# A change to a kernel

A Trainium2 kernel in raw Bass for eight cores. Each change is traced through the code before it is run; then its result is given, and at the end why.

## The inputs

From the reference program:

~~~python
kernel_name = 'mk_recurrent_d1_jaxref_2048_2eecd5'
~~~

The reference program's inputs, by name, type and shape, before any split over the cores:

~~~text
L0_attn_x: float32 [8, 2048, 2048]
L0_attn_cache_k: float32 [2, 4096, 4, 1, 128]
L0_attn_cache_v: float32 [2, 4096, 4, 1, 128]
L0_attn_wqkv: float32 [3072, 2048]
L0_attn_wo: float32 [2048, 2048]
L0_attn_norm_w: float32 [2048]
L0_ffn_w_gate: float32 [8192, 2048]
L0_ffn_w_up: float32 [8192, 2048]
L0_ffn_w_down: float32 [2048, 8192]
L0_ffn_ln_weight: float32 [8192]
~~~

## The kernel

This version passes the check below. Parts that the changes do not touch are left out, as marked.

~~~python
from contextlib import ExitStack
import numpy as np
import ml_dtypes
import concourse.bass as bass
import concourse.mybir as mybir
from concourse.bass_utils import run_bass_kernel_spmd
F32 = mybir.dt.float32
BF16 = mybir.dt.bfloat16
I16 = mybir.dt.int16
F16 = mybir.dt.float16
F8 = mybir.dt.float8e4
ALU = mybir.AluOpType
# ... lines 13 to 15 left out
S = 2048
D = 2048
# ... lines 18 to 21 left out
NKV = 4
NT = S // 128
NF = D // 128
# ... lines 25 to 35 left out
HPI2 = float(np.float32(np.pi / 2 - np.float64(np.float32(np.pi / 2))))
SINMAX = 3.141592502593994
# ... lines 38 to 44 stand in the diff
           ("A", 3), ("V", 3), ("B", 3), ("C", 3), ("X", 3)]
    start = {4 + 3 * k: 4 + k for k in range(6)} | {24 + 5 * k: 10 + k for k in range(6)}
    k = 0
    for i in range(3, len(UNITS) + 3):
        if i < len(UNITS):
            seq.append(("mm", i))
        for back, what in ((3, "C"), (3, "X"), (2, "B"), (1, "V"), (0, "A")):
# ... lines 52 to 63 left out
def att_schedule(k):
    seq = [("sc", 0)]
    slots = {0: [("onA", 0)], 1: [("onB", 0), ("onA", 1)], 2: [("ot", 0), ("onB", 1), ("onA", 2)],
             3: [("ot", 1), ("onB", 2), ("onA", 3)], 4: [("ot", 2), ("onB", 3)], 5: [("ot", 3)]}
    many = (1, 1, 1, 2, 1, 1, 2, 1, 1, 2, 1, 2)
    for hh in range(4 * NH):
        qb, h = divmod(hh, NH)
        if hh + 1 < 4 * NH:
            seq.append(("sc", hh + 1))
        if qb > 0:
# ... lines 74 to 80 stand in the diff
                    k += 1
        seq.append(("pv", hh))
    seq += [("piece", i) for i in range(k, 128)]
# ... lines 84 to 90 stand in the diff
ATT = att_schedule(NPQ)
# ... lines 92 to 106 stand in the diff
def unit_evictions(i):
    return sum(UNITS[n][1] < 5 for n in range(i + 1)), sum(UNITS[n][1] == 5 for n in range(i + 1))
# ... lines 109 to 115 left out
def quad_pieces(q):
# ... lines 117 to 120 left out
    elif 56 <= q < 120:
# ... lines 122 to 127 left out
PNO = {p: n for n, p in enumerate(PIECES)}
# ... lines 129 to 134 stand in the diff
        self.n = 0
class Chain:
    def __init__(self, eng, own):
        self.eng, self.own, self.last = eng, own, None
    def wait(self):
        if self.last is not None:
            self.eng.wait_ge(self.last.h, self.last.n)
    def done(self, inst, sem=None):
        sem = sem or self.own
        inst.then_inc(sem.h, 1)
        sem.n += 1
# ... lines 146 to 153 stand in the diff
    "dsum dtot dtm dwsc d8 d8_st0 d8_st1 "
    "hvar hrr hsp dw_in0 dw_in1 dw_in2 dw_in3 dw_in4 dw_in5 dw_in6 dw_in7 dw_in8 hr_in hb htm htev dm gsil "
# ... lines 156 to 164 stand in the diff
HS, SG0, D8, CI, SB, LNW, SG1 = 28672, 31744, 92288, 194688, 198784, 204928, 206976
DWO = [f * 2048 for f in range(14)] + [XA[i // 7] + (i % 7) * 2048 for i in range(50)]
HF, HR, HI, HB, XR, SA, GO = 153728, WP, 194688, 186496, 198784, 202880, 204928
ARENA = 208064
EARLY = 204928
def build_program():
    nc = bass.Bass("TRN2", target_bir_lowering=False)
    def dram(name, shape, dt, kind):
        return nc.dram_tensor(name, shape, dt, kind=kind).ap()
# ... lines 174 to 179 left out
    normw_d = dram("normw", [1, D], F32, "ExternalInput")
    lnw_d = dram("lnw", [1, DI], F32, "ExternalInput")
# ... lines 182 to 184 left out
    tpos_np = (ii[:, None] + 128 * np.arange(NT)[None, :]).astype(np.float32)
    ident_d = nc.inline_tensor(np.eye(128, dtype=ml_dtypes.bfloat16), "identc").ap()
    neg_d = nc.inline_tensor(neg_np, "negc").ap()
# ... lines 188 to 195 stand in the diff
    def small(name, cols, dt=F32):
        return nc.alloc_sbuf_tensor(name, [128, cols], dt).ap()
    ident = small("ident", 128, BF16)
    onesq = small("onesq", 128)
    names = "c_ax c_ag c_au o_ssq o_r o_ax o_sp o_t1 o_t2 h_ss h_mx h_r h_ax h_sp h_t1 h_t2 h_ad".split()
    stat = {n: small(n, NT) for n in names}
    o_inv = small("o_inv", 4)
    hss = small("hss", NT * NB)
# ... lines 204 to 207 left out
    def st(name, i):
        return stat[name][:, i:i + 1]
    arena = nc.alloc_sbuf_tensor("arena", [128, ARENA // 2], BF16)
    places = {}
    def at(name, off, cols, dt):
        key = (name, off, cols)
        if key not in places:
            a = arena.ap()[:, off // 2:off // 2 + cols * (4 if dt == F32 else 1 if dt == F8 else 2) // 2]
            places[key] = a if dt == BF16 else a.bitcast(dt)
        return places[key]
# ... lines 218 to 225 left out
    def vdst(t):
        return at("v", VT + t * 1032, 516, BF16).rearrange("p (g n) -> p g n", n=129)[:, :, 0:128]
# ... lines 228 to 231 left out
    def fp(k):
        return at("fp", FP[k % 4], 1024, F32)
    def xt(t):
# ... lines 235 to 244 stand in the diff
        return at("ob", OB + (qb % 2) * 16384 + j * 4096, n, BF16)
    def xa(p, i, f=0, n=128):
        return at("xa", XA[p] + i * 2048 + f * 256, n, BF16 if i < 3 else F16)
    def wb(nb, i, f=0, n=512):
        return at("wb", WB[nb % 2] + i * 4096 + f * 512, n, F8)
    def hs(k):
        return at("hs", HS + (k % 3) * 1024, 512, BF16)
    def sb(i):
        return at("sb", SB + i * 2048, 512, F32)
    def unit(k):
        q, i = divmod(k, 2)
# ... lines 256 to 258 left out
    banks = [nc.alloc_psum_tensor(f"bank{i}", [128, 512], F32) if i >= 4 else None for i in range(8)]
# ... lines 260 to 272 stand in the diff
    def psrc(p):
        if p[0] == "w":
            _, nb, j, r = p
            return (wg_d, wu_d)[r % 2][nb][:, ((r // 2) * 4 + j) * 1024:((r // 2) * 4 + j + 1) * 1024]
        return wd_d[p[1] // 2][:, (p[1] % 2) * 1024:(p[1] % 2 + 1) * 1024]
    def sync_program(e, s):
# ... lines 279 to 281 left out
            e.dma_start(wp(k), wsrc(k)).then_inc(s[f"pc_in{k % 2}"].h, 16)
# ... lines 283 to 289 stand in the diff
                e.wait_ge(s["ci"].h, cis)
                if sums:
# ... lines 292 to 300 stand in the diff
                        dw_d[:, f0:f1, :]).then_inc(s[f"dw_in{g}"].h, 16)
        load_x(0)
        load_x(1)
        e.dma_start(ident, ident_d).then_inc(s["c_ident"].h, 16)
        e.dma_start(freq, bass.AP(freq_d.tensor, 0, [[0, 128], [1, 64]])).then_inc(s["c_freq"].h, 16)
        e.dma_start(tpos, tpos_d).then_inc(s["c_tpos"].h, 16)
# ... lines 307 to 341 stand in the diff
                k = item[1] // 4
                e.wait_ge(s["scm"].h, fills_before(4 * k + 4))
                load_q(k + 3)
            elif item[0] == "piece":
# ... lines 346 to 348 left out
                    load_piece(item[1] + 2)
# ... lines 350 to 355 stand in the diff
                e.wait_ge(s["woe"].h, wo_n + 1)
# ... lines 357 to 363 stand in the diff
                        load_xa(p)
            elif item[0] == "first" and item[1] + 4 < 16:
# ... lines 366 to 368 left out
        e.wait_ge(s["wom"].h, 64)
# ... lines 370 to 396 left out
        for i in range(3):
            e.wait_ge(s[f"h_st{i}"].h, (NB * NT - i + 2) // 3 * 16)
        for i in range(4):
            e.wait_ge(s[f"sa_st{i}"].h, 16 * 16)
        e.wait_ge(s["ci"].h, len(CNO))
        e.wait_ge(s["hsq"].h, NB * NT)
# ... lines 403 to 409 left out
        for i in range(2):
            e.wait_ge(s[f"out_st{i}"].h, NT * 2 * 16)
# ... lines 412 to 415 left out
    def finish(e, s, t):
        for n in range(4):
# ... lines 418 to 428 left out
            if k == NT * 4 - 1:
                for z in (k - 1, k):
                    e.wait_ge(s["osum"].h, z + 1)
                    e.dma_start(out_d[t * 128:(t + 1) * 128, (z % 4) * 512:(z % 4 + 1) * 512],
# ... lines 433 to 439 stand in the diff
                            wqkvT_d[hf * 1024:(hf + 1) * 1024, COLS[m]:COLS[m] + 512].rearrange(
                                "(c p) n -> p c n", p=128)).then_inc(s[f"wq_in{k % 2}"].h, 16)
# ... lines 442 to 463 stand in the diff
                            woT_d[hf * 1024:(hf + 1) * 1024, o * 512:(o + 1) * 512].rearrange(
# ... lines 465 to 467 left out
        def load_lnw(nb):
            if nb >= 2:
                e.wait_ge(s["hln"].h, (nb - 1) * NT)
# ... lines 471 to 477 left out
        for q in range(1, NQD - 7):
# ... lines 479 to 485 left out
            if p % 2 == 0:
# ... lines 487 to 489 left out
                differ("t1", nb, j, 3, 5, 0)
            else:
                e.wait_ge(s["t1"].h, 4 * nb + j + 1)
# ... lines 493 to 496 left out
                    differ("t4", nb, 3, 6, 1, 4)
# ... lines 498 to 545 stand in the diff
            if item[0] == "sc":
# ... lines 547 to 558 stand in the diff
                        dst = (n % 2) * 2 + half
                        if cc < 0:
                            mm = e.matmul(bank(dst), kT(g, c), qT, start=True, stop=True)
                        else:
                            e.matmul(bank(dst, cc * 128, 512 - cc * 128), kT(g, c), qT[:, cc * 128:512],
                                     start=True, stop=True)
                            mm = e.matmul(bank(dst, cc * 128, 128), ident, neg, start=False, stop=True,
                                          skip_group_check=True)
                    mm.then_inc(s["scm"].h, 1)
            elif item[0] == "pv":
                hh = item[1]
                qb, h = divmod(hh, NH)
# ... lines 571 to 576 stand in the diff
                        last = 4 * qb + j
                        for c in range(last + 1):
# ... lines 579 to 602 stand in the diff
                                  at("wo", WO + (k % 2) * 16384 + f * 1024, 512, BF16),
                                  start=(f == 0), stop=(f == NF - 1))
                mm.then_inc(s["wom"].h, 1)
                wo_n += 1
                if wo_n == 48:
                    e.wait_ge(s["wsum"].h, 1)
# ... lines 609 to 615 stand in the diff
                mm = e.matmul(bank(dst), xa(p, a, f), wb(nb, b, f), start=(start and f == 0), stop=(f == 7),
                              skip_group_check=not start)
            mm.then_inc(s["prod"].h, 1)
        for q in range(NQD + 1):
            nb, p = divmod(q, 8)
            x, y, w = q % 2, 2 + q % 2, 4 + q % 2
            if q < NQD:
                if nb == 0:
                    e.wait_ge(s[f"xa_in{p}"].h, 48)
# ... lines 625 to 640 left out
            if q < NQD:
# ... lines 642 to 645 left out
                if p == 0:
                    e.wait_ge(s["t1"].h, 4 * (nb + 1))
# ... lines 648 to 654 left out
            if q == 55:
                e.wait_ge(s["dtot"].h, 1)
                e.matmul(bank(6, 0, 1), onesq, wtot[:, 2:3], start=True, stop=True).then_inc(s["dtm"].h, 1)
        e.wait_ge(s["si1"].h, NQD)
        e.wait_ge(s["si0"].h, NQD)
        e.wait_ge(s["hprod"].h, NB * NT)
        e.wait_ge(s["hsq"].h, NB * NT)
        e.wait_ge(s["dwsc"].h, 1)
        def turn(t, b):
# ... lines 664 to 667 left out
            for i in range(8):
                mm = e.transpose(banks[6 + n % 2].ap().bitcast(BF16)[:, i * 128:(i + 1) * 128],
                                 at("hb", HB + ((b // 2) % 2) * 4096 + ((b % 2) * 8 + i) * 256, 128, BF16), ident)
            mm.then_inc(s["htm"].h, 1)
        for b in range(8):
            turn(0, b)
        for t in range(NT):
            e.wait_ge(s["htev"].h, 8 * (t + 1))
            for half in range(2):
                if t > 0:
                    e.wait_ge(s["gsil"].h, (t - 1) * 4 + half * 2 + 2)
                for f in range(NI):
                    if t == 0 and half == 0 and f in (0, 14, 21, 28, 35, 42, 49, 56, 63):
                        e.wait_ge(s[f"dw_in{max(f // 7 - 1, 0)}"].h, 16)
                    for n in range(2):
                        mm = e.matmul(bank(half * 2 + n), at("hf", HF + (t % 2) * 16384 + f * 256, 128, BF16),
# ... lines 684 to 686 left out
                mm.then_inc(s["dm"].h, 1)
    def vector_program(v, s):
# ... lines 689 to 698 left out
        def tables():
# ... lines 700 to 708 left out
            for half in range(2):
# ... lines 710 to 721 left out
                c.done(v.tensor_scalar(r[half], r[half], SINMAX, -SINMAX, ALU.min, ALU.max), s["red"])
            stab = at("st", ST, 2048, F32).rearrange("p (t n) -> p t n", n=128)
# ... lines 724 to 726 left out
        def scale_tables(t):
            ct, stb = at("ct", CT + t * 256, 64, F32), at("st", ST + t * 512, 128, F32)
# ... lines 729 to 740 stand in the diff
                t = item[1]
                v.wait_ge(s[f"x_in{t % 2}"].h, (t // 2 + 1) * 16)
                c.done(v.reduce_max(st("c_max", t), xt(t), axis=AX.X))
                c.done(v.tensor_reduce(st("c_min", t), xt(t), axis=AX.X, op=ALU.min))
            elif what == "V":
                t = item[1]
                m, t1 = st("c_m", t), st("c_t1", t)
                v.wait_ge(s["xs"].h, t + 1)
# ... lines 749 to 757 left out
            elif what == "B":
                t = item[1]
                m, r, t1, t2 = st("c_m", t), st("c_r", t), st("c_t1", t), st("c_t2", t)
                v.wait_ge(s["rr"].h, t + 1)
# ... lines 762 to 771 left out
                c.done(v.tensor_scalar(st("c_sp", t), t2, 127.0, r, ALU.mult, ALU.mult))
                c.wait()
                c.done(v.tensor_scalar(st("c_bp", t), m, st("c_sp", t), -1.0, ALU.mult, ALU.mult), s["spb"])
                ax = st("c_ax", t)
                c.done(v.tensor_single_scalar(ax, t1, INV127, ALU.mult))
                if t > 0:
                    scale_tables(t)
# ... lines 779 to 791 stand in the diff
                if m == 5:
                    continue
                n = unit_evictions(i)[0]
                t2 = at("rt2", RT, 512, F32)
                t1 = at("rt1", RT + 2048, 512, F32).rearrange("p (h k n) -> p h k n", k=2, n=64)
# ... lines 797 to 829 stand in the diff
            src = at("ci", CI + (n % 2) * 2048, 1024, I16)
            if p[0] == "w":
                _, nb, j, r = p
                if nb >= 2 and j + r == 0:
                    v.wait_ge(s["prod"].h, MADE[("P3", 8 * nb - 9)])
                dst, sem = wb(nb, (0, 5, 1, 2)[r], 2 * j, 1024), s["tern"]
            else:
# ... lines 837 to 839 left out
                dst, sem = at("d8", D8 + (i % 2) * 1024, 1024, F8), s["d8"]
            c.wait()
            c.done(v.tensor_scalar(dst, src, 1.0, -1.0, ALU.min, ALU.max, saturate=False), sem)
# ... lines 843 to 846 left out
        def sums(p):
            a11, a12, a22 = (xa(p, i, 0, 1024) for i in range(3))
            s1, s2, s3, s4 = (xa(p, i, 0, 1024) for i in range(3, 7))
            a21 = at("a21", XA[p] + 6 * 2048, 1024, BF16)
            v.wait_ge(s[f"xa_in{p}"].h, 48)
            c.done(v.tensor_tensor(s1, a21, a22, ALU.add), s["asum"])
            c.done(v.tensor_tensor(s3, a11, a21, ALU.subtract), s["asum"])
            c.wait()
# ... lines 855 to 862 stand in the diff
            if what == "pv":
                hh = item[1]
                qb, h = divmod(hh, NH)
                for jp in range(2):
                    inv = o_inv[:, 2 * jp:2 * jp + 2]
                    b = bank(4 + jp)
                    v.wait_ge(s["pvm"].h, 2 * hh + jp + 1)
                    c.wait()
                    c.done(v.reciprocal(inv, bass.AP(b.tensor, b.offset + 128, [b.ap[0], [129, 2]])))
                    dst = ob(qb, 2 * jp, 4096).rearrange("p (j n) -> p j n", n=2048)[:, :, h * 128:(h + 1) * 128]
# ... lines 873 to 876 left out
            elif what == "piece" and item[1] % 2:
                k = item[1]
                v.wait_ge(s["pc_in1"].h, (k // 2 + 1) * 16)
                c.done(v.reduce_sum(wacc[:, k:k + 1], wp(k), axis=AX.X, apply_absolute_value=True), s["pcv"])
            elif what == "onA":
                _, qb, j = item
# ... lines 883 to 885 left out
                v.wait_ge(s["osq"].h, n + 1)
# ... lines 887 to 891 left out
            elif what == "onB":
                _, qb, j = item
                n = qb * 4 + j
                r, t1, t2 = st("o_r", n), st("o_t1", n), st("o_t2", n)
                v.wait_ge(s["orr"].h, n + 1)
                small_rsqrt(r, t2, t1)
                c.wait()
                c.done(v.tensor_scalar(t1, st("o_sp", n), r, 1e-5, ALU.mult, ALU.max))
                c.wait()
                c.done(v.tensor_single_scalar(st("o_ax", n), t1, INV127, ALU.mult))
                c.done(v.reciprocal(t2, t1))
                c.wait()
# ... lines 904 to 919 stand in the diff
                if r == 1:
                    differ("t1", 0, j, 3, 5, 0)
                elif r == 3:
# ... lines 923 to 925 left out
            elif what == "sums":
                sums(item[1])
            elif what == "wo":
                _, qb, o, j = item
                v.wait_ge(s["wom"].h, wo_n + 1)
# ... lines 931 to 937 stand in the diff
                        sem, count = summed(k)
                        v.wait_ge(s[sem].h, count)
                    c.done(v.reduce_sum(wtot[:, 0:2], wacc.rearrange("p (w n) -> p w n", n=64), axis=AX.X), s["wsum"])
                    v.wait_ge(s["wtm"].h, 1)
                    c.wait()
                    c.done(v.tensor_scalar(wsc[:, 0:2], bank(6, 0, 2), 1.0 / NEL, 1e-5, ALU.mult, ALU.max))
# ... lines 944 to 966 left out
        v.wait_ge(s["wom"].h, 64)
# ... lines 968 to 1012 left out
        r, t1, t2 = stat["h_r"], stat["h_t1"], stat["h_t2"]
# ... lines 1014 to 1062 left out
        for t in range(NT):
# ... lines 1064 to 1070 left out
            if t + 1 < NT:
                for q in range(2, 4):
                    quantize(t + 1, q)
                    turned(t + 1, 2 * q)
# ... lines 1075 to 1081 stand in the diff
            a.wait_ge(s[f"pc_in{k % 2}"].h, (k // 2 + 1) * 16)
            c.done(a.activation(wp(k), wp(k), ACT.Abs, accum_out=wacc[:, k:k + 1]), s["pc"])
        def round_piece(p):
            n, k = PNO[p], CNO[p]
            a.wait_ge(s[f"fp_in{n % 4}"].h, (n // 4 + 1) * 16)
            if k >= 2:
                prior = [x for x, z in CNO.items() if z < k - 1]
                nw = sum(x[0] == "w" for x in prior)
                a.wait_ge(s["tern"].h, nw)
                if k - 1 - nw:
                    a.wait_ge(s["d8"].h, k - 1 - nw)
            sc = wsc[:, 5:6] if p[0] == "d" else wsc[:, 2 + p[3] % 2:3 + p[3] % 2]
            c.done(a.activation(at("ci", CI + (k % 2) * 2048, 1024, I16), fp(n), ACT.Copy, scale=sc), s["ci"])
        def sum_down(p):
            n = PNO[p]
            a.wait_ge(s[f"fp_in{n % 4}"].h, (n // 4 + 1) * 16)
            c.done(a.activation(fp(n), fp(n), ACT.Abs, accum_out=dacc[:, p[1]:p[1] + 1]), s["dsum"])
        for item in QKV:
            what = item[0]
            if what == "A":
                t = item[1]
                a.wait_ge(s[f"x_in{t % 2}"].h, (t // 2 + 1) * 16)
                if t > 0:
                    a.wait_ge(s["xb"].h, t)
# ... lines 1106 to 1108 left out
            elif what == "V":
                t = item[1]
                a.wait_ge(s["var"].h, t + 1)
# ... lines 1112 to 1114 left out
            elif what == "tab":
                for half in range(2):
                    a.wait_ge(s["red"].h, half + 1)
                    src = at("ared", TMP + 6144 + half * 4096, 1024, F32)
                    if half == 0:
                        dst = at("st", ST, 2048, F32).rearrange("p (t n) -> p t n", n=128)[:, :, 0:64]
                        src = src.rearrange("p (t n) -> p t n", n=64)
                    else:
                        dst = at("ctall", CT, 1024, F32)
                    c.done(a.activation(dst, src, ACT.Sin), s["sin"])
            elif what == "B":
                t = item[1]
                a.wait_ge(s["spb"].h, t + 1)
                c.wait()
                c.done(a.activation(at("xi", XI, 2048, I16), xt(t), ACT.Identity, bias=st("c_bp", t),
                                    scale=st("c_sp", t)), s["xi"])
            elif what == "rope":
                i = item[1]
                t, m = UNITS[i]
# ... lines 1134 to 1148 stand in the diff
                hh = item[1]
                qb, h = divmod(hh, NH)
                if hh >= 2:
                    a.wait_ge(s["pvm"].h, 2 * (hh - 1))
                for fill in range(2 * qb + 2):
                    n = fills_before(hh) + fill
                    a.wait_ge(s["scm"].h, n + 1)
# ... lines 1156 to 1171 left out
            elif what == "onA":
                _, qb, j = item
                n = qb * 4 + j
                a.wait_ge(s["pve"].h, 32 * (qb + 1))
                c.wait()
                c.done(a.activation(at("sq", SQ, D, BF16), ob(qb, j), ACT.Square, accum_out=st("o_ssq", n)), s["osq"])
                a.wait_ge(s["ovar"].h, n + 1)
# ... lines 1179 to 1191 left out
        def silu(i, q, src):
            c.done(a.activation(at("sg", (SG0, SG1)[i], 512, BF16), src, ACT.Silu,
                                scale=st("c_ag", 2 * (q % 8) + i)), s[f"si{i}"])
# ... lines 1195 to 1202 left out
        a.wait_ge(s["wom"].h, 64)
# ... lines 1204 to 1278 left out
~~~

## The check

Each version is built for the chip and then run in the instruction-level simulator with its race detector on. The run must end, and the outputs must be finite and agree with the reference within bounds. A version can fail by a data race, a semaphore race, a deadlock, NaN or inf, wrong values, a read of memory that it has not written, or a refusal by the build. The simulator fills memory that was never written with NaN and refuses most reads of bytes that still belong to an earlier tile.

## Change 1, to the kernel above

~~~diff
--- before.py
+++ after.py
@@ -38,7 +38,13 @@
 NEL = float(D * DI)
 GROUPS = ((0, 1, 2, 3), (4, 5, 6, 7, 8, 9), (10, 11, 12, 13, 14, 15))
 GROUP_OF = {t: g for g, ts in enumerate(GROUPS) for t in ts}
-UNITS = [(t, m) for ts in GROUPS for m in range(6) for t in ts]
+MORDER = ((0, 1, 2, 3, 4, 5), (4, 5, 0, 1, 2, 3), (2, 3, 0, 1, 4, 5))
+UNITS = [(t, m) for ts, ms in zip(GROUPS, MORDER) for m in ms for t in ts]
+WLOADS = [(g, m) for g in range(3) for m in MORDER[g][0 if g == 0 else 2:]]
+WLOAD = {(g, m): max(i for i, (z, n) in enumerate(WLOADS) if n == m and z <= g) for g in range(3) for m in range(6)}
+OORDER = ((0, 1, 2, 3), (2, 3, 0, 1), (0, 1, 2, 3), (2, 3, 0, 1))
+OLOADS = [(qb, o) for qb in range(4) for o in OORDER[qb][0 if qb == 0 else 2:]]
+OLOAD = {(qb, o): max(i for i, (z, n) in enumerate(OLOADS) if n == o and z <= qb) for qb in range(4) for o in range(4)}
 def qkv_schedule():
     seq = [("A", 0), ("V", 0), ("B", 0), ("C", 0), ("X", 0), ("mm", 0), ("A", 1), ("V", 1), ("tab",),
            ("B", 1), ("C", 1), ("X", 1), ("mm", 1), ("A", 2), ("V", 2), ("B", 2), ("C", 2), ("X", 2), ("mm", 2),
@@ -74,7 +80,7 @@
             seq += [(what, qb - 1, j) for what, j in slots.get(h, [])]
             if h >= 4:
                 first = sum(many[:h - 4])
-                seq += [("wo", qb - 1, n // 4, n % 4) for n in range(first, first + many[h - 4])]
+                seq += [("wo", qb - 1, OORDER[qb - 1][n // 4], n % 4) for n in range(first, first + many[h - 4])]
             for _ in range(2):
                 if k < 128:
                     seq.append(("piece", k))
@@ -84,7 +90,7 @@
     seq += [("onA", 3, 0), ("onA", 3, 1), ("onB", 3, 0), ("ot", 3, 0), ("onA", 3, 2), ("onB", 3, 1), ("ot", 3, 1),
             ("onA", 3, 3), ("onB", 3, 2), ("ot", 3, 2), ("onB", 3, 3), ("ot", 3, 3)]
     for n in range(16):
-        seq += [("wo", 3, n // 4, n % 4), ("first", n)]
+        seq += [("wo", 3, OORDER[3][n // 4], n % 4), ("first", n)]
     seq += [("sums", p) for p in range(4)]
     return seq
 QKV, NPQ = qkv_schedule()
@@ -92,15 +98,6 @@
 def summed(k):
     odd = sum(i % 2 for i in range(NPQ, k + 1))
     return ("pcv", odd) if k >= NPQ and k % 2 else ("pc", k + 1 - odd)
-BATCH = {}
-for _item in QKV + ATT:
-    if _item[0] in ("X", "ot"):
-        for _half in range(2):
-            BATCH[_item + (_half,)] = len(BATCH)
-    elif _item[0] == "tp":
-        BATCH[_item] = len(BATCH)
-NBATCH = len(BATCH)
-NBATCH_QKV = sum(k[0] in ("X", "tp") for k in BATCH)
 def fills_before(hh):
     qb, h = divmod(hh, NH)
     return sum(NH * (2 * b + 2) for b in range(qb)) + h * (2 * qb + 2)
@@ -129,6 +126,9 @@
 CNO = {p: n for n, p in enumerate(p for p in PIECES if p[0] != "s")}
 def pieces_done(n):
     return sum(p[0] != "s" for p in PIECES[:n]), sum(p[0] == "s" for p in PIECES[:n])
+def stored(g, i):
+    last = unit_evictions(max(n for n, (t, m) in enumerate(UNITS) if GROUP_OF[t] == g))[0]
+    return sum(n % 8 == i for n in range(1, last + 1))
 class Sem:
     def __init__(self, handle):
         self.h = handle
@@ -146,8 +146,9 @@
         self.last = sem
 SEMS = (
     "dve act c_ident c_neg c_norm c_freq c_tpos red sin tab vset "
-    "x_in0 x_in1 xs var rr spb xi xb tmm tev xf_st wq_in0 wq_in1 mm evq evv rot qs_st0 qs_st1 "
-    "pc_in0 pc_in1 pc pcv qh_in0 qh_in1 qh_in2 scm ex pvm pve osq ovar orr oxi oq wo_in0 wo_in1 wom woe "
+    "x_in0 x_in1 xs var rr spb xi xb xT0 xT1 xq_st0 xq_st1 wq_in0 wq_in1 mm evq evv rot kT_in "
+    "rq_st0 rq_st1 rq_st2 rq_st3 rq_st4 rq_st5 rq_st6 rq_st7 "
+    "pc_in0 pc_in1 pc pcv qh_in0 qh_in1 qh_in2 scm ex pvm pve osq ovar orr oxi oq oT0 oT1 wo_in0 wo_in1 wom woe "
     "sa_st0 sa_st1 sa_st2 sa_st3 wsum wtm wsc "
     "xa_in0 xa_in1 xa_in2 xa_in3 xa_in4 xa_in5 xa_in6 xa_in7 asum fp_in0 fp_in1 fp_in2 fp_in3 ci tern t1 t2 t3 t4 "
     "prod cp1 cp2 cp3 si0 si1 g0 u1 u0 hprod hsq hln h_st0 h_st1 h_st2 lnw_in0 lnw_in1 "
@@ -156,9 +157,10 @@
     "xr_in0 xr_in1 sa_in0 sa_in1 osum out_st0 out_st1"
 ).split()
 KT, VT, WP = 0, 16384, 32896
-XF, WQ, XT, XI, XB, QS, RT, RQ, CT, ST = 49280, 114816, 147584, 163968, 168064, 172160, 184448, 188544, 191616, 195712
+XF, WQ, XT, XI, XB, RQ, RT, CT, ST = 49280, 114816, 147584, 163968, 168064, 176256, 184448, 191616, 195712
 TMP = 131200
-PR, QH, OB, QOF, WO, OI, QO, SQ, SAS, NRM = 49280, 82048, 94336, 127104, 143488, 176256, 180352, 184448, 188544, 200704
+QH, PR, OB, QOF, WO, OI, SQ, SAS, NRM = 49280, 61568, 94336, 127104, 143488, 176256, 184448, 188544, 200704
+QO = [180352, 192640]
 XA = [49280 + p * 14336 for p in range(3)] + [94336 + p * 14336 for p in range(5)]
 WB = [0, 166016]
 FP = [WP, WP + 4096, WP + 8192, WP + 12288]
@@ -188,8 +190,8 @@
     freq_d = nc.inline_tensor(freq_np, "freqc").ap()
     tpos_d = nc.inline_tensor(tpos_np, "tposc").ap()
     out_d = dram("out", [S, D], F32, "ExternalOutput")
-    xf_d = dram("xf", [NT, 128, D], BF16, "Internal")
-    qT_d = dram("qT", [4, 128, 4, S], BF16, "Internal")
+    xq_d = dram("xq", [S, D], BF16, "Internal")
+    qk_d = dram("qk", [S, 2560], BF16, "Internal")
     sA_d = dram("sA", [S, D], BF16, "Internal")
     h_d = dram("h", [NT, 128, DI], BF16, "Internal")
     dw_d = dram("dw", [128, NI, D], F8, "Internal")
@@ -235,10 +237,12 @@
         return at("xt", XT + (t % 2) * 8192, 2048, F32)
     def xf(t, f):
         return at("xf", XF + t * 4096 + f * 256, 128, BF16)
+    def xb(t):
+        return at("xbt", XB + (t % 2) * 4096, 2048, BF16)
     def wq(k, f):
         return at("wq", WQ + (k % 2) * 16384 + f * 1024, 512, BF16)
     def rq(i):
-        return at("rq", RQ + (i % 3) * 1024, 512, BF16)
+        return at("rq", RQ + (i % 8) * 1024, 512, BF16)
     def prob(hh, c, c0, n):
         return at("pr", PR + (hh % 2) * 16384 + c * 1024 + c0 * 2, n, BF16)
     def ob(qb, j, n=2048):
@@ -260,13 +264,9 @@
     quad = nc.alloc_psum_tensor("quad", [128, 2048], F32)
     def bank(i, c0=0, n=512):
         return banks[i].ap()[:, c0:c0 + n] if i >= 4 else quad.ap()[:, i * 512 + c0:i * 512 + c0 + n]
-    def tbank(b):
-        i = 6 + b % 2 if b < NBATCH_QKV else 7
-        return banks[i].ap().bitcast(BF16)
     def swapped(b):
         return bass.AP(b.tensor, b.offset + 64, [b.ap[0], [128, 4], [-64, 2], [1, 64]])
     COLS = [0, 512, 1024, 1536, 2048, 2560]
-    GM = [(g, m) for g in range(3) for m in range(6)]
     def wsrc(k):
         w, i = divmod(k, 64)
         return (wg_d, wu_d)[w][i // 4][:, (i % 4) * 2048:(i % 4 + 1) * 2048]
@@ -283,7 +283,14 @@
         def load_q(k):
             qb, hg = divmod(k, 4)
             dst = at("qh", QH + (k % 3) * 4096, 2048, BF16).rearrange("p (h n) -> p h n", n=512)
-            e.dma_start(dst, qT_d[hg][:, :, qb * 512:(qb + 1) * 512]).then_inc(s[f"qh_in{k % 3}"].h, 16)
+            e.dma_start_transpose(dst, qk_d[qb * 512:(qb + 1) * 512, hg * 512:(hg + 1) * 512]).then_inc(
+                s[f"qh_in{k % 3}"].h, 16)
+        def load_k(g):
+            for i in range(8):
+                e.wait_ge(s[f"rq_st{i}"].h, stored(g, i) * 16)
+            t0, t1 = GROUPS[g][0], GROUPS[g][-1] + 1
+            dst = at("kTall", KT, NKV * S, BF16).rearrange("p (h n) -> p h n", n=S)[:, :, t0 * 128:t1 * 128]
+            e.dma_start_transpose(dst, qk_d[t0 * 128:t1 * 128, 2048:2560]).then_inc(s["kT_in"].h, 16)
         def load_fp(n):
             if n >= 4:
                 cis, sums = pieces_done(n - 3)
@@ -292,9 +299,10 @@
                     e.wait_ge(s["dsum"].h, sums)
             e.dma_start(fp(n), psrc(PIECES[n])).then_inc(s[f"fp_in{n % 4}"].h, 16)
         def load_xa(p):
-            for dst, src in ((xa(p, 0, 0, 2048), xf_d[2 * p]), (xa(p, 2, 0, 1024), xf_d[2 * p + 1][:, 1024:2048]),
-                             (at("a21", XA[p] + 6 * 2048, 1024, BF16), xf_d[2 * p + 1][:, 0:1024])):
-                e.dma_start(dst, src).then_inc(s[f"xa_in{p}"].h, 16)
+            r0, r1, r2 = 256 * p, 256 * p + 128, 256 * p + 256
+            for dst, src in ((xa(p, 0, 0, 2048), xq_d[r0:r1, :]), (xa(p, 2, 0, 1024), xq_d[r1:r2, 1024:2048]),
+                             (at("a21", XA[p] + 6 * 2048, 1024, BF16), xq_d[r1:r2, 0:1024])):
+                e.dma_start_transpose(dst.rearrange("p (f n) -> p f n", n=128), src).then_inc(s[f"xa_in{p}"].h, 16)
         def load_dw(g):
             f0, f1 = (0, 14) if g == 0 else (7 * g + 7, min(7 * g + 14, NI))
             e.dma_start(at("dwg", DWO[f0], (f1 - f0) * D, F8).rearrange("p (f n) -> p f n", n=D),
@@ -307,35 +315,35 @@
         e.dma_start(neg, neg_d).then_inc(s["c_neg"].h, 16)
         load_piece(0)
         load_piece(1)
-        stores = 0
         for item in QKV:
             if item[0] == "B" and item[1] + 2 < NT:
                 e.wait_ge(s["xi"].h, item[1] + 1)
                 load_x(item[1] + 2)
             elif item[0] == "X":
                 t = item[1]
-                e.wait_ge(s["tev"].h, BATCH[item + (1,)] + 1)
-                e.dma_start(xf_d[t], at("xft", XF + t * 4096, 2048, BF16)).then_inc(s["xf_st"].h, 16)
+                e.wait_ge(s["xb"].h, t + 1)
+                e.dma_start_transpose(at("xft", XF + t * 4096, 2048, BF16).rearrange("p (f n) -> p f n", n=128),
+                                      xb(t)).then_inc(s[f"xT{t % 2}"].h, 16)
+                e.dma_start(xq_d[t * 128:(t + 1) * 128, :], xb(t)).then_inc(s[f"xq_st{t % 2}"].h, 16)
             elif item[0] == "tp":
-                t, m = UNITS[item[1]]
-                ts = GROUPS[GROUP_OF[t]]
-                if m < 4 and t == ts[-1]:
-                    n = len(ts) * 128
-                    e.wait_ge(s["tev"].h, BATCH[item] + 1)
-                    src = at("qs", QS + (stores % 2) * 6144, 4 * n, BF16).rearrange("p (h n) -> p h n", n=n)
-                    e.dma_start(qT_d[m][:, :, ts[0] * 128:ts[0] * 128 + n], src).then_inc(
-                        s[f"qs_st{stores % 2}"].h, 16)
-                    stores += 1
+                i = item[1]
+                t, m = UNITS[i]
+                n = unit_evictions(i)[0]
+                e.wait_ge(s["rot"].h, n)
+                e.dma_start(qk_d[t * 128:(t + 1) * 128, m * 512:(m + 1) * 512], rq(n)).then_inc(
+                    s[f"rq_st{n % 8}"].h, 16)
+                for g in range(2):
+                    if i == 24 + 36 * g + 8:
+                        load_k(g)
+                        if g == 0:
+                            e.wait_ge(s["mm"].h, 24)
+                            for k in range(3):
+                                load_q(k)
             elif item[0] == "piece":
                 sem, count = summed(item[1])
                 e.wait_ge(s[sem].h, count)
                 load_piece(item[1] + 2)
-        for i in range(2):
-            e.wait_ge(s[f"qs_st{i}"].h, 6 * 16)
-        e.wait_ge(s["xf_st"].h, NT * 16)
-        e.wait_ge(s["mm"].h, len(UNITS))
-        for k in range(3):
-            load_q(k)
+        load_k(2)
         wo_n = 0
         for item in ATT:
             if item[0] == "pv" and item[1] % 4 == 3 and item[1] // 4 + 3 < 16:
@@ -350,6 +358,16 @@
                 elif item[1] == 127:
                     for n in range(4):
                         load_fp(n)
+            elif item[0] == "ot":
+                _, qb, j = item
+                n = qb * 4 + j
+                e.wait_ge(s["oq"].h, n + 1)
+                if j == 0:
+                    e.wait_ge(s["mm"].h, len(UNITS))
+                    if qb > 0:
+                        e.wait_ge(s["wom"].h, 16 * qb)
+                e.dma_start_transpose(at("qoft", QOF + j * 4096, 2048, BF16).rearrange("p (f n) -> p f n", n=128),
+                                      at("qot", QO[n % 2], D, BF16)).then_inc(s[f"oT{n % 2}"].h, 16)
             elif item[0] == "wo":
                 _, qb, o, j = item
                 t = qb * 4 + j
@@ -357,7 +375,9 @@
                 e.dma_start(sA_d[t * 128:(t + 1) * 128, o * 512:(o + 1) * 512],
                             at("sas", SAS + (wo_n % 4) * 1024, 512, BF16)).then_inc(s[f"sa_st{wo_n % 4}"].h, 16)
                 wo_n += 1
-                if item[1:] == (3, 0, 0):
+                if wo_n == 49:
+                    for i in range(2):
+                        e.wait_ge(s[f"xq_st{i}"].h, NT // 2 * 16)
                     e.wait_ge(s["pvm"].h, 128)
                     e.wait_ge(s["pve"].h, 128)
                     for p in range(4):
@@ -433,7 +453,7 @@
                                 at("xr", XR + (z % 2) * 2048, 512, F32)).then_inc(s[f"out_st{z % 2}"].h, 16)
     def gpsimd_program(e, s):
         def load_wq(k):
-            m = GM[k][1]
+            m = WLOADS[k][1]
             dst = at("wqb", WQ + (k % 2) * 16384, NF * 512, BF16).rearrange("p (c n) -> p c n", n=512)
             for hf in range(2):
                 e.dma_start(dst[:, hf * 8:hf * 8 + 8, :],
@@ -442,22 +462,16 @@
         load_wq(0)
         e.wait_ge(s["tab"].h, 1)
         load_wq(1)
-        done = 0
-        for k in range(2, len(GM)):
-            done += len(GROUPS[GM[k - 2][0]])
-            e.wait_ge(s["mm"].h, done)
+        for k in range(2, len(WLOADS)):
+            e.wait_ge(s["mm"].h, max(i for i, (t, m) in enumerate(UNITS) if WLOAD[GROUP_OF[t], m] == k - 2) + 1)
             load_wq(k)
         e.wait_ge(s["mm"].h, len(UNITS))
-        for i in range(2):
-            e.wait_ge(s[f"qs_st{i}"].h, 6 * 16)
-        e.wait_ge(s["tmm"].h, NBATCH_QKV)
-        e.wait_ge(s["tev"].h, NBATCH_QKV)
+        e.wait_ge(s["evq"].h, unit_evictions(len(UNITS) - 1)[0])
         e.dma_start(at("nrm", NRM, D, BF16), bass.AP(normw_d.tensor, 0, [[0, 128], [1, D]])).then_inc(
             s["c_norm"].h, 16)
-        for k in range(16):
+        for k, (qb, o) in enumerate(OLOADS):
             if k >= 2:
-                e.wait_ge(s["wom"].h, 4 * (k - 1))
-            o = k % 4
+                e.wait_ge(s["wom"].h, max(16 * z + 4 * OORDER[z].index(n) for z, n in OLOAD if OLOAD[z, n] == k - 2) + 4)
             dst = at("wob", WO + (k % 2) * 16384, NF * 512, BF16).rearrange("p (c n) -> p c n", n=512)
             for hf in range(2):
                 e.dma_start(dst[:, hf * 8:hf * 8 + 8, :],
@@ -498,48 +512,24 @@
             if p == 4 and nb >= 2:
                 load_lnw(nb)
     def tensor_program(e, s):
-        def batch(b, srcs):
-            if b < NBATCH_QKV:
-                if b >= 2:
-                    e.wait_ge(s["tev"].h, b - 1)
+        def evicted(i):
+            nq, nv = unit_evictions(i)
+            if UNITS[i][1] < 5:
+                e.wait_ge(s["evq"].h, nq)
             else:
-                e.wait_ge(s["tev"].h, b)
-            for i, src in enumerate(srcs):
-                mm = e.transpose(tbank(b)[:, i * 128:(i + 1) * 128], src, ident)
-            mm.then_inc(s["tmm"].h, 1)
-        e.wait_ge(s["c_ident"].h, 16)
-        k = 0
+                e.wait_ge(s["evv"].h, nv)
         for item in QKV:
-            if item[0] == "X":
-                t = item[1]
-                e.wait_ge(s["xb"].h, t + 1)
-                for half in range(2):
-                    batch(BATCH[item + (half,)],
-                          [at("xb", XB + (half * 8 + i) * 256, 128, BF16) for i in range(8)])
-            elif item[0] == "mm":
+            if item[0] == "mm":
                 i = item[1]
                 t, m = UNITS[i]
-                g = GROUP_OF[t]
-                k = g * 6 + m
+                k = WLOAD[GROUP_OF[t], m]
                 e.wait_ge(s[f"wq_in{k % 2}"].h, (k // 2 + 1) * 32)
-                e.wait_ge(s["tev"].h, BATCH[("X", t, 1)] + 1)
-                if i >= 6:
-                    nq, nv = unit_evictions(i - 6)
-                    if UNITS[i - 6][1] < 5:
-                        e.wait_ge(s["evq"].h, nq)
-                    else:
-                        e.wait_ge(s["evv"].h, nv)
+                e.wait_ge(s[f"xT{t % 2}"].h, (t // 2 + 1) * 16)
+                if i >= 8:
+                    evicted(i - 8)
                 for f in range(NF):
-                    mm = e.matmul(bank(i % 6), xf(t, f), wq(k, f), start=(f == 0), stop=(f == NF - 1))
+                    mm = e.matmul(bank(i % 8), xf(t, f), wq(k, f), start=(f == 0), stop=(f == NF - 1))
                 mm.then_inc(s["mm"].h, 1)
-            elif item[0] == "tp":
-                i = item[1]
-                e.wait_ge(s["rot"].h, unit_evictions(i)[0])
-                batch(BATCH[item], [rq(unit_evictions(i)[0])[:, r * 128:(r + 1) * 128] for r in range(4)])
-        e.wait_ge(s["tev"].h, NBATCH_QKV)
-        nq, nv = unit_evictions(len(UNITS) - 1)
-        e.wait_ge(s["evq"].h, nq)
-        e.wait_ge(s["evv"].h, nv)
         e.wait_ge(s["c_neg"].h, 16)
         wo_n = 0
         for item in ATT:
@@ -547,12 +537,17 @@
                 hh = item[1]
                 qb, h = divmod(hh, NH)
                 g, k = h // 4, hh // 4
+                if h == 0:
+                    e.wait_ge(s["kT_in"].h, (1, 2, 3, 3)[qb] * 16)
                 e.wait_ge(s[f"qh_in{k % 3}"].h, (k // 3 + 1) * 16)
                 qT = at("qh", QH + (k % 3) * 4096 + (h % 4) * 1024, 512, BF16)
                 for fill in range(2 * qb + 2):
                     n = fills_before(hh) + fill
                     if n >= 2:
                         e.wait_ge(s["ex"].h, n - 1)
+                    else:
+                        evicted(88 + 2 * n)
+                        evicted(89 + 2 * n)
                     for half in range(2):
                         c = fill * 2 + half
                         cc = c - 4 * qb
@@ -571,6 +566,8 @@
                 g = h // 4
                 e.wait_ge(s["ex"].h, fills_before(hh + 1))
                 for jp in range(2):
+                    if hh == 0:
+                        evicted(92 + jp)
                     if hh > 0:
                         e.wait_ge(s["pve"].h, 2 * (hh - 1) + jp + 1)
                     for j in (2 * jp, 2 * jp + 1):
@@ -579,24 +576,21 @@
                             mm = e.matmul(bank(4 + jp, (j % 2) * 129, 129), prob(hh, c, j * 128, 128), v129(c, g),
                                           start=(c == 0), stop=(c == last))
                     mm.then_inc(s["pvm"].h, 1)
-            elif item[0] == "ot":
-                _, qb, j = item
-                e.wait_ge(s["oq"].h, qb * 4 + j + 1)
-                for half in range(2):
-                    batch(BATCH[item + (half,)],
-                          [at("qo", QO + (half * 8 + i) * 256, 128, BF16) for i in range(8)])
             elif item[0] == "wo":
                 _, qb, o, j = item
-                k = qb * 4 + o
+                k = OLOAD[qb, o]
+                if wo_n == 0:
+                    evicted(94)
+                    evicted(95)
                 if qb < 3:
-                    if wo_n > 0:
-                        e.wait_ge(s["woe"].h, wo_n)
-                    dst = 6
+                    if wo_n > 1:
+                        e.wait_ge(s["woe"].h, wo_n - 1)
+                    dst = 6 + wo_n % 2
                 else:
                     e.wait_ge(s["woe"].h, max(wo_n - 3, 48))
                     e.wait_ge(s["ex"].h, fills_before(64))
                     dst = wo_n % 4
-                e.wait_ge(s["tev"].h, BATCH[("ot", qb, j, 1)] + 1)
+                e.wait_ge(s[f"oT{j % 2}"].h, (2 * qb + j // 2 + 1) * 16)
                 e.wait_ge(s[f"wo_in{k % 2}"].h, (k // 2 + 1) * 32)
                 for f in range(NF):
                     mm = e.matmul(bank(dst), at("qof", QOF + j * 4096 + f * 256, 128, BF16),
@@ -609,7 +603,6 @@
                     e.wait_ge(s["woe"].h, 48)
                     e.matmul(bank(6, 0, 2), onesq, wtot[:, 0:2], start=True, stop=True).then_inc(s["wtm"].h, 1)
         e.wait_ge(s["woe"].h, 64)
-        e.wait_ge(s["tev"].h, NBATCH)
         def product(name, q, dst, a, b, start):
             nb, p = divmod(q, 8)
             for f in range(8):
@@ -729,12 +722,8 @@
             c.wait()
             c.done(v.tensor_scalar_mul(ct, ct, st("c_ax", t)))
             c.done(v.tensor_scalar_mul(stb, stb, st("c_ax", t)))
-        def evict(b, dst, n):
-            v.wait_ge(s["tmm"].h, b + 1)
-            c.done(v.tensor_copy(dst, tbank(b)[:, 0:n]), s["tev"])
         c.done(v.memset(onesq, 1.0))
         c.done(v.memset(at("vall", VT, NT * 516, BF16), 1.0), s["vset"])
-        stores = 0
         for item in QKV:
             what = item[0]
             if what == "A":
@@ -779,13 +768,10 @@
             elif what == "C":
                 t = item[1]
                 v.wait_ge(s["xi"].h, t + 1)
-                if t > 0:
-                    v.wait_ge(s["tmm"].h, BATCH[("X", t - 1, 1)] + 1)
-                c.done(v.tensor_copy(at("xbt", XB, 2048, BF16), at("xi", XI, 2048, I16)), s["xb"])
-            elif what == "X":
-                t = item[1]
-                for half in range(2):
-                    evict(BATCH[item + (half,)], at("xfh", XF + t * 4096 + half * 2048, 1024, BF16), 1024)
+                if t >= 2:
+                    v.wait_ge(s[f"xT{t % 2}"].h, (t // 2) * 16)
+                    v.wait_ge(s[f"xq_st{t % 2}"].h, (t // 2) * 16)
+                c.done(v.tensor_copy(xb(t), at("xi", XI, 2048, I16)), s["xb"])
             elif what == "rope":
                 i = item[1]
                 t, m = UNITS[i]
@@ -797,33 +783,17 @@
                 ct, stb = at("ct", CT + t * 256, 64, F32), at("st", ST + t * 512, 128, F32)
                 v.wait_ge(s["mm"].h, i + 1)
                 c.wait()
-                c.done(v.tensor_tensor(t1, bank(i % 6).rearrange("p (h k n) -> p h k n", k=2, n=64),
+                c.done(v.tensor_tensor(t1, bank(i % 8).rearrange("p (h k n) -> p h k n", k=2, n=64),
                                        bass.AP(ct.tensor, ct.offset, [ct.ap[0], [0, 4], [0, 2], [1, 64]]), ALU.mult))
                 c.done(v.tensor_tensor(t2.rearrange("p (h k n) -> p h k n", k=2, n=64),
-                                       bank(i % 6).rearrange("p (h k n) -> p h k n", k=2, n=64),
+                                       bank(i % 8).rearrange("p (h k n) -> p h k n", k=2, n=64),
                                        bass.AP(stb.tensor, stb.offset, [stb.ap[0], [0, 4], [64, 2], [1, 64]]),
                                        ALU.mult), s["evq"])
-                if n > 3:
-                    v.wait_ge(s["tmm"].h, BATCH[("tp", QROPE[n - 4])] + 1)
+                if n > 8:
+                    v.wait_ge(s[f"rq_st{n % 8}"].h, ((n - 1) // 8) * 16)
                 c.wait()
                 c.done(v.tensor_tensor(rq(n).rearrange("p (h k n) -> p h k n", k=2, n=64), t1, swapped(t2), ALU.add),
                        s["rot"])
-            elif what == "tp":
-                i = item[1]
-                t, m = UNITS[i]
-                ts = GROUPS[GROUP_OF[t]]
-                v.wait_ge(s["tmm"].h, BATCH[item] + 1)
-                src = tbank(BATCH[item])[:, 0:512].rearrange("p (h n) -> p h n", n=128)
-                if m == 4:
-                    dst = at("kTall", KT, NKV * S, BF16).rearrange("p (h n) -> p h n", n=S)[:, :, t * 128:(t + 1) * 128]
-                else:
-                    n = len(ts) * 128
-                    if t == ts[0] and stores >= 2:
-                        v.wait_ge(s[f"qs_st{stores % 2}"].h, (stores // 2) * 16)
-                    dst = at("qs", QS + (stores % 2) * 6144, 4 * n, BF16).rearrange("p (h n) -> p h n", n=n)[
-                        :, :, (t - ts[0]) * 128:(t - ts[0] + 1) * 128]
-                    stores += t == ts[-1]
-                c.done(v.tensor_copy(dst, src), s["tev"])
         def clip(p):
             n = CNO[p]
             v.wait_ge(s["ci"].h, n + 1)
@@ -855,8 +825,9 @@
             c.done(v.tensor_tensor(s2, s1, a11, ALU.subtract), s["asum"])
             c.wait()
             c.done(v.tensor_tensor(s4, a12, s2, ALU.subtract), s["asum"])
-        v.wait_ge(s["xf_st"].h, NT * 16)
         v.wait_ge(s["mm"].h, len(UNITS))
+        for i in range(8):
+            v.wait_ge(s[f"rq_st{i}"].h, 160)
         wo_n = 0
         for item in ATT:
             what = item[0]
@@ -904,16 +875,10 @@
                 c.done(v.tensor_scalar(st("o_sp", n), t2, 127.0, r, ALU.mult, ALU.mult))
                 c.wait()
                 c.done(v.tensor_scalar_mul(at("oi", OI, D, I16), ob(qb, j), st("o_sp", n)))
-                if n > 0:
-                    v.wait_ge(s["tmm"].h, BATCH[("ot", (n - 1) // 4, (n - 1) % 4, 1)] + 1)
-                c.wait()
-                c.done(v.tensor_copy(at("qot", QO, D, BF16), at("oi", OI, D, I16)), s["oq"])
-            elif what == "ot":
-                _, qb, j = item
-                if qb > 0 and j == 0:
-                    v.wait_ge(s["wom"].h, 16 * qb)
-                for half in range(2):
-                    evict(BATCH[item + (half,)], at("qofh", QOF + j * 4096 + half * 2048, 1024, BF16), 1024)
+                if n >= 2:
+                    v.wait_ge(s[f"oT{n % 2}"].h, (n // 2) * 16)
+                c.wait()
+                c.done(v.tensor_copy(at("qot", QO[n % 2], D, BF16), at("oi", OI, D, I16)), s["oq"])
             elif what == "first":
                 j, r = divmod(item[1], 4)
                 clip(FIRST[item[1]])
@@ -931,7 +896,7 @@
                 if wo_n >= 4:
                     v.wait_ge(s[f"sa_st{wo_n % 4}"].h, (wo_n // 4) * 16)
                 c.done(v.tensor_scalar_mul(at("sas", SAS + (wo_n % 4) * 1024, 512, BF16),
-                                           bank(6 if qb < 3 else wo_n % 4), st("o_ax", qb * 4 + j)), s["woe"])
+                                           bank(6 + wo_n % 2 if qb < 3 else wo_n % 4), st("o_ax", qb * 4 + j)), s["woe"])
                 wo_n += 1
                 if wo_n == 48:
                     for k in (126, 127):
@@ -1075,7 +1040,6 @@
                     turned(t + 1, 2 * q + 1)
             for n in range(2, 4):
                 combine(t, n)
-    QROPE = [i for i, (t, m) in enumerate(UNITS) if m < 5]
     def scalar_program(a, s):
         c = Chain(a, s["act"])
         def sum_piece(k):
@@ -1134,15 +1098,11 @@
                 if m == 5:
                     a.wait_ge(s["mm"].h, i + 1)
                     a.wait_ge(s["vset"].h, 1)
-                    c.done(a.activation(vdst(t), bank(i % 6).rearrange("p (g n) -> p g n", n=128), ACT.Copy,
+                    c.done(a.activation(vdst(t), bank(i % 8).rearrange("p (g n) -> p g n", n=128), ACT.Copy,
                                         scale=st("c_ax", t)), s["evv"])
             elif what == "piece":
                 sum_piece(item[1])
-        a.wait_ge(s["xf_st"].h, NT * 16)
         a.wait_ge(s["mm"].h, len(UNITS))
-        a.wait_ge(s["tev"].h, NBATCH_QKV)
-        for i in range(2):
-            a.wait_ge(s[f"qs_st{i}"].h, 6 * 16)
         for item in ATT:
             what = item[0]
             if what == "sc":
~~~

### Trace

1. Hunks in order.
- Orders: `MORDER`, `UNITS`, `WLOADS`, `OORDER` and `OLOADS` change unit and weight-load order. `BATCH` goes.
- Semaphores: `tmm`, `tev`, `xf_st` and `qs_st*` go. `xT*`, `xq_st*`, `kT_in`, `rq_st0..7` and `oT*` come.
- SBUF: XB holds two slots, RQ holds eight, QO is a list of two, and QH and PR trade places.
- DRAM: `xq_d` and `qk_d` replace `xf_d` and `qT_d`.
- Sync: DMA transposes fill XF, QH, kT, QOF and XA; loads of k and q come early from a `tp` test.
- GpSimd: reload waits follow the load lists.
- Tensor: no `batch` PE transposes; QKV uses banks `i % 8`; `c_ident` wait removed; `kT_in` wait added.
- Vector: transpose evictions removed, their waits replaced or removed; scalar: waits removed.

2. SBUF map. XF is 49280 to 114816, WQ to 147584, XT to 163968, XI to 168064, XB to 176256, RQ to 184448. RT follows, ending at 188544; CT is 191616 to 195712 and ST runs to 203904. In attention QH is 49280 to 61568, PR to 94336, OB to 127104, QOF to 143488, WO to 176256, OI to 180352, QO[0] to 184448, SQ to 188544, SAS to 192640, QO[1] to 196736. Within each phase no two overlap.

3. Weight slots. Group 0 makes loads 0 to 5, group 1 loads 6 to 9 (m 0,1,2,3), group 2 loads 10 to 13 (m 0,1,4,5). `WLOAD[1,4]` is 4, last read by unit 29, so load 6 waits `mm` 30. `WLOAD[2,2]` is 8, last read by unit 65, so load 10 waits 66. The waits cover the reuse.

4. PSUM. Unit i uses bank i % 8 and waits `evicted(i - 8)`. The first score fills use banks 0,1 then 2,3, and wait for units 88,89 then 90,91. The first pv uses banks 4 and 5 after 92 and 93; wo uses 6 and 7 after 94 and 95. Each is the last unit of its bank, so these handovers are closed.

5. RQ ring. The n-th rotation writes slot n % 8 and for n > 8 waits `((n - 1) // 8) * 16`. At n = 9 that is 16 on `rq_st1`, from store 1; at n = 80 it is 144 on `rq_st0`, nine earlier stores. 80 rotations give ten per slot, matching the final 160. XB likewise: `C` for t = 2 waits 16 on both `xT0` and `xq_st0`.

6. Early loads on sync. Who issues `load_k(0)` and `load_q(0..2)`? Only `if i == 24 + 36 * g + 8:` inside `elif item[0] == "tp":`, with g = 0 giving i = 32 and g = 1 giving i = 68. Group 0 has units 0 to 23, group 1 units 24 to 59 with six tiles per m. `MORDER[1]` is (4, 5, 0, 1, 2, 3), so 24 to 29 are m = 4 and 30 to 35 are m = 5. Unit 32 is therefore t = 6, m = 5, a V unit. Unit 68 is in group 2, with (68 - 60) // 6 = 1, so m = 3.

7. Does a `("tp", 32)` item exist? The lines that append `tp` are left out and unchanged, but the old consumers fix the rule. The old vector `tp` branch treated every m other than 4 as a Q store and counted `stores += t == ts[-1]`, while sync counted stores only under `m < 4`; an m = 5 item would have put the two counts out of step in a passing version. `QROPE` likewise lists only m < 5 as having a `tp`. The new sync branch agrees: with m = 5 it would store to columns 2560 to 3072 of `qk_d`, which is 2560 wide. So `tp` is emitted for m < 5 only, and i = 32 never comes. In the old order unit 32 would have been m = 1.

8. Consequence. The g = 0 body is skipped, including `for k in range(3): load_q(k)`. After the QKV loop sync calls only `load_k(2)`; the old unconditional `load_q` loop is removed. In ATT, `load_q(k + 3)` begins at pv 3 with load 3, after waiting `scm` for `fills_before(4)`.

9. Tensor at sc 0: it waits `kT_in` at 16, which loads 1 or 2 can satisfy, then `e.wait_ge(s[f"qh_in{k % 3}"].h, (k // 3 + 1) * 16)`, that is `qh_in0` at 16. The only increment of `qh_in0` available is load 3, which sync issues only after `scm` reaches 8, and `scm` comes from tensor fills after this wait. Tensor and sync wait on each other. This holds on every schedule. Even with that wait gone, `kT_in` would end at 32 while qb = 2 asks for 48.

10. `kT_in` takes several DMAs with intermediate waits. Is load 1 complete before load 2 can add to the count? Sync places no wait on `kT_in` between them. The Trainium skill's DMA page warns that two transfers in flight on one semaphore can jointly fill an intermediate count. A semaphore race is possible at the wait for 16, depending on timing and on what the detector reports.

11. The identity. The removed `e.wait_ge(s["c_ident"].h, 16)` guarded `ident`; the mask matmul `e.matmul(bank(dst, cc * 128, 128), ident, neg, ...` still reads it, after only `c_neg`. Issue order of the two loads on sync is not completion order, per the same skill page. No printed line closes this, so it would be a data race. It stands after the `qh_in0` wait in tensor's order, so the stall comes before it.

12. Transposes all issue from sync, which keeps them one stream; the skill's corruption warning concerns different streams. Dtypes are bf16 and destinations are SBUF.

13. Weighing. The missing q loads stop tensor at its first score on every schedule; the identity race lies behind that stop, and the shared `kT_in` is only possible. The forecast is a deadlock at `qh_in0`, with a race report the main alternative.

Verdict before the run: it deadlocks (chance of passing: 4 in 100).

### Result

The version deadlocked.

~~~text
DeadlockException: Deadlock detected!
simulate(): machine quiescent with 5 timeline(s) still parked — deadlock:
  Core 0: PE waits for SP, SP waits for PE.
  Core 0: PE is stuck at I-6033 (EventSemaphore, just before kernel.py:558): qh_in0 (Sem142) is 0 and must be >= 16. SP I-389 (DmaTransposeAnt, kernel.py:286) would add 16, but comes 1 instruction after I-388, where SP is stuck; 4 more instructions would add to it.
  Core 0: SP is stuck at I-388 (EventSemaphore, just before kernel.py:286): scm (Sem145) is 0 and must be >= 8. PE I-6039 (Matmult, kernel.py:560) would add 1, but comes 6 instructions after I-6033, where PE is stuck; 319 more instructions would add to it.
  Core 0: PL is stuck at I-3492 (EventSemaphore, just before kernel.py:477): wom (Sem158) is 0 and must be >= 4. PE I-6657 (Matmult, kernel.py:596) would add 1, but comes 624 instructions after I-6033, where PE is stuck; 63 more instructions would add to it.
  Core 0: ACT is stuck at I-33652 (EventSemaphore, just before kernel.py:1123): scm (Sem145) is 0 and must be >= 1. PE I-6039 (Matmult, kernel.py:560) would add 1, but comes 6 instructions after I-6033, where PE is stuck; 319 more instructions would add to it.
  Core 0: DVE is stuck at I-25710 (EventSemaphore, just before kernel.py:842): pvm (Sem147) is 0 and must be >= 1. PE I-6061 (Matmult, kernel.py:576) would add 1, but comes 28 instructions after I-6033, where PE is stuck; 127 more instructions would add to it.
~~~

## Trying a fix

Steps 6 to 9 found it: no `tp` 32 exists, so `load_q(0)` never feeds `qh_in0`, and PE and SP wait in a circle. Offset 12 names units 36 and 72, both m = 0. The patch also closes steps 10 and 11 and an unordered reuse of SBUF.

~~~diff
--- before.py
+++ after.py
@@ -160,6 +160,6 @@
 XF, WQ, XT, XI, XB, RQ, RT, CT, ST = 49280, 114816, 147584, 163968, 168064, 176256, 184448, 191616, 195712
 TMP = 131200
-QH, PR, OB, QOF, WO, OI, SQ, SAS, NRM = 49280, 61568, 94336, 127104, 143488, 176256, 184448, 188544, 200704
-QO = [180352, 192640]
+QH, PR, OB, QOF, WO, OI, SQ, SAS, NRM = 49280, 61568, 94336, 127104, 143488, 176256, 192640, 188544, 200704
+QO = [180352, 184448]
 XA = [49280 + p * 14336 for p in range(3)] + [94336 + p * 14336 for p in range(5)]
 WB = [0, 166016]
@@ -287,4 +287,6 @@
                 s[f"qh_in{k % 3}"].h, 16)
         def load_k(g):
+            if g > 0:
+                e.wait_ge(s["kT_in"].h, 16 * g)
             for i in range(8):
                 e.wait_ge(s[f"rq_st{i}"].h, stored(g, i) * 16)
@@ -334,5 +336,5 @@
                     s[f"rq_st{n % 8}"].h, 16)
                 for g in range(2):
-                    if i == 24 + 36 * g + 8:
+                    if i == 24 + 36 * g + 12:
                         load_k(g)
                         if g == 0:
@@ -468,4 +470,6 @@
         e.wait_ge(s["mm"].h, len(UNITS))
         e.wait_ge(s["evq"].h, unit_evictions(len(UNITS) - 1)[0])
+        for i in range(2):
+            e.wait_ge(s[f"xq_st{i}"].h, NT // 2 * 16)
         e.dma_start(at("nrm", NRM, D, BF16), bass.AP(normw_d.tensor, 0, [[0, 128], [1, D]])).then_inc(
             s["c_norm"].h, 16)
@@ -531,4 +535,5 @@
                     mm = e.matmul(bank(i % 8), xf(t, f), wq(k, f), start=(f == 0), stop=(f == NF - 1))
                 mm.then_inc(s["mm"].h, 1)
+        e.wait_ge(s["c_ident"].h, 16)
         e.wait_ge(s["c_neg"].h, 16)
         wo_n = 0
~~~

Both early loads now run, the `kT_in` loads follow one another, and PE waits for `ident`. GpSimd's `xq_st` waits at 128 protect XB from the WO load. Swapping SQ with QO[1] keeps scalar's CI writes off a buffer the last transpose may still read; scalar's last Square is ordered before CI through `ovar`. Every added wait is fed by DMAs already issued or independent of it. Left-out handovers and transpose layouts remain the risk. Chance of passing: 77 in 100.

The patched version passed the check.

The pass confirms that loads issued at units 36 and 72 end the stall; the patched version was not run on a chip. This cures the fault. The early loads remain, four units later, and SP now waits for each key load before issuing the next. The other hunks were not tested alone. Calling the QO[1] handover to CI an "unordered" reuse guesses at left-out scalar lines; by the printed lines a wait on `oT1` for 128 in `round_piece` should serve too, but it was not run.

## Why change 1 failed

A wait needs an increment that does not itself depend on that wait. A load tied to a fixed item index is issued only if the schedule emits that item. Both rules come from the code and the message.

Before the change, SP issued the three query loads unconditionally after the QKV loop, so no index could lose them. A chip would hang too, because these are the program's own semaphore waits.

The trace in hindsight. Steps 6 to 9 decided it. Step 7 inferred the `tp` rule from printed consumers, since the appending lines are left out; the results support it.

Step 2 is incomplete: "Within each phase no two overlap" holds only for the regions that it lists, and CI is not among them. QO[1] is 192640 to 196736 and CI starts at 194688; `clip(FIRST[item[1]])` reads CI in the same attention list. The patched version moves QO[1] to 184448. SQ then overlaps CI instead, but the printed writers of both are on the scalar engine, and its last Square is ordered before CI through `ovar`. Whether the old placement raced was not run.

Step 4 counts the PSUM handovers closed, but the trace nowhere looks at XB's handover to WO: GpSimd had no direct wait for the last two stores to `xq_d`, of tiles 14 and 15, before loading over XB. The earlier stores are ordered through the `xq_st` waits in `C`. The patched version adds that wait; no run tested it alone.

Step 11 claims too much with "so it would be a data race". The failing run stopped before the mask matmul, and the patched version restores the wait. On a chip the DMA page's ordered increments cover it if both loads use all 16 engines; the shape of `neg` is not printed.

In step 10, PE did pass its first wait on the shared `kT_in`, since it stands at the `qh_in0` wait that follows, and the message names no semaphore race; the later waits were not reached. The patched version keeps the one semaphore and orders its loads.

To carry over. When a change reorders a schedule and hangs one-time loads on a fixed item index, look up which item that index now names and whether the schedule emits it at all.
